# A change to a kernel

A Trainium2 kernel in raw Bass. Each change is traced through the code before it is run; then its result is given, and at the end why.

## The inputs

From the reference program:

~~~python
kernel_name = 'mk_audio_tower_d1_tok_audfeat512_r4_549df8'
~~~

The reference program's inputs, by name, type and shape:

~~~text
x: float32 [32, 1024, 48]
L0_tok_chan_w: float32 [64, 8]
L0_tok_chan_b: float32 [64, 8]
L0_tok_conv_w: float32 [128, 512, 8]
L0_tok_marker: float32 [128]
L0_attn_qkv_w: float32 [384, 128]
L0_attn_qkv_b: float32 [384]
L0_attn_out_w: float32 [128, 128]
L0_attn_out_b: float32 [128]
L0_ffn_Wg: float32 [128, 8]
L0_ffn_bg: float32 [8]
L0_ffn_W1: float32 [8, 128, 128]
L0_ffn_b1: float32 [8, 128]
L0_ffn_W2: float32 [8, 128, 128]
L0_ffn_b2: float32 [8, 128]
~~~

## The kernel

This version passes the check below. Parts that the changes do not touch are left out, as marked.

~~~python
from contextlib import ExitStack
import numpy as np
import concourse.bass as bass
from concourse import mybir
ALU = mybir.AluOpType
ACT = mybir.ActivationFunctionType
F32 = mybir.dt.float32
F32R = mybir.dt.float32r
I32 = mybir.dt.int32
AX = mybir.AxisListType
P = 128
BATCH, T_RAW, CHANS = 32, 1024, 48
PATCH, PER_CHAN, MAX_CHANS = 8, 8, 64
TOKENS = T_RAW // PATCH
HID = 128
HEADS, HD = 8, 16
EXPERTS = 8
KCH = PATCH * CHANS // P
GB = 4
GROUPS = BATCH // GB
GT = GB * TOKENS
TILES = BATCH + 1
MT = BATCH
EPS = 1e-5
SCALE = HD ** -0.5
XSLOTS = 4
EARLY = 5
COLS = {}
def _columns():
    at = 0
# ... lines 31 to 35 left out
        COLS[name] = (at, n)
        at += n
    return at
NCOLS = _columns()
def audio_tower_kernel(nc, xt, convw, consts, wqkv, wo, w1, w2, b2bd, out):
# ... lines 41 to 43 left out
    with ctx:
# ... lines 45 to 48 left out
        cst = sb("cst", [P, NCOLS])
        def const(name):
            at, n = COLS[name]
            return cst[:, at:at + n]
        conv_sb = sb("conv_sb", [P, KCH, PER_CHAN, HID])
        weff = sb("weff", [P, KCH, HID])
        cbw = sb("cbw", [P, KCH, HID])
        ones = sb("ones", [P, P])
        pe_bias = sb("pe_bias", [P, HID])
        x_sb = sb("x_sb", [P, XSLOTS, KCH, GT])
        h = sb("h", [P, TILES, HID])
        stats = sb("stats", [P, TILES, 6])
# ... lines 61 to 63 left out
        wqkv_sb = sb("wqkv_sb", [P, 5, HID])
        wo_sb = sb("wo_sb", [P, HID])
        ident_r = sb("ident_r", [P, P], F32R)
        ones_head = sb("ones_head", [P, 2, 32])
        xn = sb("xn", [P, 2, GB, HID])
        xnT = sb("xnT", [P, 2, GT])
        xnT_m = sb("xnT_m", [P, 1])
# ... lines 71 to 81 left out
        negm = [sb(f"negm{s}", [P, P], F32R) for s in range(2)]
# ... lines 83 to 91 left out
        km_pad = sb("km_pad", [P, P])
# ... lines 93 to 95 left out
        km_stack = sb("km_stack", [P, HEADS // 2, P], F32R)
        qm_shift = sb("qm_shift", [P, 2 * 120 + HEADS])
        vm_heads, bv_wide = cbw[:, 0, :], cbw[:, 1, :]
# ... lines 99 to 106 left out
        w1_sb = conv_flat[:, 0:EXPERTS * HID].rearrange("p (e n) -> p e n", e=EXPERTS)
        w2_sb = conv_flat[:, EXPERTS * HID:2 * EXPERTS * HID].rearrange("p (e n) -> p e n", e=EXPERTS)
        b2_sb = conv_flat[:, 2 * EXPERTS * HID:(2 * EXPERTS + GB) * HID].rearrange("p (b n) -> p b n", b=GB)
# ... lines 110 to 117 left out
        at = TILES * P
# ... lines 119 to 124 left out
        wgrpT = sb("wgrpT", [P, P])
        banks = ctx.enter_context(nc.psum_tensor("banks", [P, 8, 512], F32))
        def bank(n, k=1):
            return banks[:, n:n + k, :].rearrange("p a b -> p (a b)")
        consts_in = sem("consts_in")
        conv_in = sem("conv_in")
        weights_in = sem("weights_in")
        ffn_in = sem("ffn_in")
        x_in = [sem(f"x_in{s}") for s in range(XSLOTS)]
# ... lines 134 to 143 left out
        bias_sum = sem("bias_sum")
        setup_xn = sem("setup_xn")
        stats_done = sem("stats_done")
# ... lines 147 to 149 left out
        pe_bias_done = sem("pe_bias_done")
        weff_done = sem("weff_done")
        tok_done = sem("tok_done")
        h_done = sem("h_done")
# ... lines 154 to 156 left out
        xn_done = sem("xn_done")
        ready = {k: sem(f"{k}_ready") for k in ("xnT", "q", "qp", "k", "kp", "v", "smk", "out")}
        taken = {k: sem(f"{k}_taken") for k in ("xnT", "q", "qp", "k", "kp", "v", "smk", "out")}
        setup_ready = sem("setup_ready")
        setup_taken = sem("setup_taken")
        marker_set = sem("marker_set")
# ... lines 163 to 172 left out
        max_scored = sem("max_scored")
# ... lines 174 to 206 left out
        def groups(eng, step):
            step(0, 0)
            with eng.Fori(1, GROUPS - 4, 2) as g:
# ... lines 210 to 213 left out
        def between(steps, g, e):
            if isinstance(g, int) and g < 3 and e % 3 == 1:
# ... lines 216 to 218 left out
        def ffn_groups(eng, experts):
            for g in range(3):
                experts(g)
            with eng.Fori(3, GROUPS - 1, 1) as g:
                experts(g)
            experts(GROUPS - 1)
            experts(GROUPS, BATCH)
        def part(n):
            return slice(0, EARLY * GB) if n == 0 else slice(EARLY * GB, TILES)
        @block.sync
        def _(sp):
            sp.dma_start(cst[:, :], consts).then_inc(consts_in, 16)
            sp.dma_start(conv_sb[:, :, :, :], convw).then_inc(conv_in, 16)
            for g in range(XSLOTS):
# ... lines 233 to 245 stand in the diff
                    dst = parts_dram[bass.ds(g, 1), which].rearrange("g h a d n -> g a h d n")[0, part]
                    sp.dma_start(dst, split[:, 2 * which + part, :].bitcast(F32)).then_inc(parts_out[which], 16)
            def stack_q(g, s):
                for e in range(2):
                    for j in range(4):
                        row = P // 2 * e + HD * j
                        src = parts_dram[bass.ds(g, 1), 0].rearrange(
                            "g (r e) a d n -> g e a d r n", e=2)[0, e, j // 2]
                        dst = q_stack[s][row:row + HD, e:HEADS:2, :, :].rearrange("p r b t -> p r (b t)")
                        sp.dma_start(dst.bitcast(F32), src).then_inc(q_stacked[s], 16)
            def stack_k(g, s):
                for e in range(2):
                    src = parts_dram[bass.ds(g, 1), 1].rearrange("g (r e) a d n -> g e (a d) r n", e=2)[0, e]
                    for j in range(2):
                        row = P // 2 * e + 2 * HD * j
                        dst = k_stack[s][row:row + 2 * HD, :, :, :].rearrange("p r b t -> p r (b t)")
                        sp.dma_start(dst.bitcast(F32), src).then_inc(k_stacked[s], 16)
            def hold(signal, value):
                sp.wait_ge(signal, value)
                if not isinstance(value, int):
                    sp.sem_inc(sp_held, 1)
            def put_both(g):
                hold(q_split, g + 1)
                put(0, g)
                hold(k_split, g + 1)
                put(1, g)
            def stack_both(g, s, late):
                if late:
                    hold(scored, (g - 1) * GB)
                hold(parts_out[0], (g + 1) * 32)
                stack_q(g, s)
                hold(parts_out[1], (g + 1) * 32)
                stack_k(g, s)
# ... lines 279 to 285 stand in the diff
                    row = P // 2 * e + HD * j
                    sp.dma_start(km_rows[row:row + HD, :],
                                 km_dram.rearrange("(r e) d -> e d r", e=2)[e],
# ... lines 289 to 294 stand in the diff
                put_both(g + 1)
            with sp.Fori(2, GROUPS - 3, 2) as g:
                ahead(g, 0)
                ahead(g + 1, 1)
            ahead(GROUPS - 2, 0)
            stack_both(GROUPS - 1, 1, True)
            def store(g):
                sp.wait_ge(y_taken, (g + 1) * EXPERTS)
                sp.dma_start(out[bass.ds(g * GB, GB), 1:TOKENS + 1, :].rearrange("b t c -> t b c"),
                             h[:, bass.ds(g * GB, GB), :]).then_inc(stored, 16)
            with sp.Fori(0, GROUPS, 1) as g:
                store(g)
            sp.wait_ge(y_taken, (GROUPS + 1) * EXPERTS)
            sp.dma_start(out[:, 0, :], h[0:BATCH, MT, :]).then_inc(stored, 16)
            sp.wait_ge(stored, 16 * (GROUPS + 1))
        @block.gpsimd
        def _(pool):
            def hold(signal, value):
                pool.wait_ge(signal, value)
                if not isinstance(value, int):
# ... lines 315 to 317 left out
            def stage_a(g, s, first):
                hold(xn_done, g + 1)
                if first:
                    pool.wait_ge(marker_set, 1)
                pool.tensor_tensor(h[:, bass.ds(g * GB, GB), :], h[:, bass.ds(g * GB, GB), :],
                                   obias[:, :].rearrange("p (a n) -> p a n", a=1).to_broadcast([P, GB, HID]),
                                   ALU.add).then_inc(h_biased, 1)
                for which, halves in ((0, ("q", "qp")), (1, ("k", "kp"))):
                    x32 = q32[:, :, :] if which == 0 else k_all[:, bass.ds(g * GB, GB), :]
# ... lines 327 to 329 left out
                    hold(taken[halves[0]], g + 1)
                    hold(taken[halves[1]], g + 1)
                    if which == 0 and (not isinstance(g, int) or g >= 1):
                        hold(ready["smk"], g)
                    pool.tensor_tensor(x32, rope_a[:, which], rope_b[:, which],
                                       ALU.add).then_inc(rope_summed, 1)
                    hold(rope_summed, 2 * g + which + 1)
                    if not isinstance(g, int) or g >= 1:
# ... lines 338 to 343 left out
            def keep_v(g, s):
                hold(taken["v"], g + 1)
                pool.tensor_copy(v_all[:, bass.ds(g * GB, GB), :], v_fix[:, s]).then_inc(v_kept, 1)
# ... lines 347 to 352 left out
            def keep(g, s):
                hold(x2t_taken, g + 1)
                pool.tensor_copy(x2T[:, bass.ds(g * GT, GT)], xnT[:, s, :]).then_inc(x2_kept, 1)
            def regroup(g):
                if not isinstance(g, int) or g >= 1:
                    hold(wT_ready, g)
                pool.tensor_copy(wgrp[:, :].rearrange("p (b e) -> p b e", b=GB),
                                 gate[:, bass.ds(g * GB, GB), :]).then_inc(wgrp_done, 1)
# ... lines 361 to 372 left out
            pool.tensor_copy(x2T[:, GROUPS * GT:], xnT[:, 0, 0:P]).then_inc(x2_kept, 1)
# ... lines 374 to 378 left out
        def _(act):
            act.wait_ge(consts_in, 16)
            nc.scalar.copy(ident_r[:, :], const("ident")).then_inc(ident_r_done, 1)
            def take_x2(g):
# ... lines 383 to 387 left out
                nc.scalar.copy(xnT[:, s, :], bank(6)).then_inc(x2t_taken, 1)
            def take_xnT(g, s):
                act.wait_ge(ready["xnT"], g + 1)
                nc.scalar.copy(xnT[:, s, :], bank(6)).then_inc(taken["xnT"], 1)
            def take_v(g, s):
                act.wait_ge(ready["v"], g + 1)
                if not isinstance(g, int) or g >= 2:
                    act.wait_ge(v_kept, g - 1)
                nc.scalar.copy(v_fix[:, s], bank(7).rearrange("p (b n) -> p b n", b=GB)).then_inc(taken["v"], 1)
            def take_smk(g):
                act.wait_ge(ready["smk"], g + 1)
                nc.scalar.copy(smk_sb[:, bass.ds(g * GB, GB), :], bank(7).rearrange("p (b n) -> p b n", b=GB)[:, :, 0:HEADS]
                               ).then_inc(taken["smk"], 1)
            def exps(n, b, late):
# ... lines 402 to 408 left out
                at, _ = COLS["hide_high"]
# ... lines 410 to 442 left out
            def take_last_x2():
# ... lines 444 to 446 left out
                nc.scalar.copy(xnT[:, 0, 0:P], bank(6)[:, 0:P]).then_inc(x2t_taken, 1)
# ... lines 448 to 451 left out
            def gelu(n, e, cols, late):
# ... lines 453 to 455 left out
                else:
                    act.wait_ge(pv_done, BATCH)
                at, _ = COLS["b1"]
                nc.scalar.activation(hid[:, e % 2, 0:cols], bank(e % 2)[:, 0:cols], ACT.Gelu,
                                     bias=cst[:, at + e:at + e + 1]).then_inc(gelu_done, 1)
            def experts(g, cols=GT):
                static = isinstance(g, int)
                rows = GB * EXPERTS if cols == GT else EXPERTS
                for e in range(EXPERTS):
                    gelu(g * EXPERTS + e, e, cols, not static or g >= 1 or e >= 2)
                    if e == 1:
                        act.wait_ge(wT_ready, g + 1)
                        if not static or g >= 1:
                            act.wait_ge(b2_ready, g)
                        nc.scalar.copy(wgrpT[0:rows, 0:min(cols, P)],
                                       bank(5)[0:rows, 0:min(cols, P)]).then_inc(wT_taken, 1)
                    between(BETWEEN, g, e)
            ffn_groups(act, experts)
        @block.vector
        def _(dve):
            v = nc.vector
            links = [0]
            def link(ins):
# ... lines 479 to 533 stand in the diff
                t = [ln_tmp[:, c, 0:n] for c in range(5)]
                y = rstd[:, tiles]
                v.tensor_tensor(t[0], me, mo, ALU.add)
                v.tensor_tensor(t[1], me, mo, ALU.subtract)
                link(v.tensor_tensor(t[2], se, so, ALU.add))
                link(v.tensor_tensor(t[3], t[1], t[1], ALU.mult))
                link(v.scalar_tensor_tensor(out=t[1], in0=t[3], scalar=float(HID) / 4, in1=t[2],
                                            op0=ALU.mult, op1=ALU.add))
                link(v.tensor_scalar(t[4], t[1], 1.0 / HID, EPS, ALU.mult, ALU.add))
                link(v.tensor_scalar(y.bitcast(I32), t[4].bitcast(I32), -0.5, float(0x5f3759df),
                                     ALU.mult, ALU.add))
                for _ in range(3):
                    link(v.tensor_tensor(t[1], y, y, ALU.mult))
                    link(v.scalar_tensor_tensor(out=t[2], in0=t[1], scalar=-0.5, in1=t[4],
                                                op0=ALU.mult, op1=ALU.mult))
                    link(v.scalar_tensor_tensor(out=y, in0=t[2], scalar=1.5, in1=y,
# ... lines 550 to 565 stand in the diff
            v.tensor_tensor(qm[:, 1:2], bank(3)[:, 1:2], cst[:, bias_at + 2:bias_at + 3],
                            ALU.add).then_inc(km_set, 1)
            dve.wait_ge(km_set, 1)
            v.tensor_scalar(km_pad[:, :].rearrange("p (a n) -> p a n", a=4)[:, :, 0:HEADS],
                            const("headmask").rearrange("p (a h) -> p a h", a=1).to_broadcast([P, 4, HEADS]),
                            qm[:, 1:2], None, ALU.mult)
            v.tensor_scalar(qm_shift[:, 120:120 + HEADS], const("headmask"), qm[:, 0:1], None, ALU.mult)
            v.tensor_scalar(qm_tiled[:, :, :],
                            const("headmask").rearrange("p (a h) -> p a h", a=1).to_broadcast([P, 16, HEADS]),
                            qm[:, 0:1], None, ALU.mult)
            v.tensor_copy(vm_row[:, :], bank(3)[0:1, 128:256])
            at, _ = COLS["low_key"]
            low_key = cst[:, at:at + 1]
            link(v.tensor_tensor(vm_heads[:, :], bank(3)[:, 128:256], const("headrows"), ALU.mult))
            v.scalar_tensor_tensor(out=one_parts[:, :], in0=const("headrows"), scalar=low_key,
                                   in1=const("headrows"), op0=ALU.mult, op1=ALU.subtract)
            link(v.tensor_scalar(vm_hid[:, :], vm_heads[:, :], low_key, None, ALU.mult))
            v.tensor_tensor(vm_parts[:, :], vm_hid[:, :], vm_heads[:, :], ALU.subtract)
            at, _ = COLS["parity"]
            for e in range(2):
                v.tensor_scalar(wo_head[:, e, :], wo_sb[:, :], cst[:, at + e:at + e + 1], None, ALU.mult)
# ... lines 587 to 598 stand in the diff
                table = const("cos" if c % 2 == 0 else "sin")
                dst = (rope_a if c % 2 == 0 else rope_b)[:, c // 2]
                dve.wait_ge(ready[name], g + 1)
                if not isinstance(g, int) or g >= 1:
                    dve.wait_ge(rope_summed, 2 * g - 1 + c // 2)
                v.scalar_tensor_tensor(out=dst, in0=bank(bank_of).rearrange("p (b t) -> p b t", b=GB),
                                       scalar=cst[:, bias_at + c:bias_at + c + 1],
                                       in1=table.rearrange("p (a t) -> p a t", a=1).to_broadcast([P, GB, TOKENS]),
                                       op0=ALU.add, op1=ALU.mult).then_inc(taken[name], 1)
            def negmax_of(n, b, s, smk_ready, late):
                dve.wait_ge(max_scored, n + 1)
                v.tensor_reduce(negmax[:, b % 2, :], bank(0, 2).rearrange("p (h t) -> p h t", h=HEADS),
                                AX.X, ALU.max, negate=True).then_inc(row_max, 1)
                dve.wait_ge(row_max, n + 1)
                if smk_ready is not None:
                    dve.wait_ge(taken["smk"], smk_ready)
                if late:
                    dve.wait_ge(scored, n - 1)
                wide = [t.rearrange("p (a h) -> p a h", a=1).to_broadcast([P, 4, HEADS])
                        for t in (smk_sb[:, bass.ds(n, 1), :].rearrange("p a h -> p (a h)"),
                                  negmax[:, b % 2, :])]
                v.scalar_tensor_tensor(out=negm[b % 2][:, :].rearrange("p (a n) -> p a n", a=4)[:, :, 0:HEADS],
                                       in0=wide[0], scalar=-1.0, in1=wide[1], op0=ALU.mult, op1=ALU.min
# ... lines 622 to 626 left out
            def norm(n, b, s):
# ... lines 628 to 631 left out
                v.tensor_tensor(attT[:, s, b], od[:, 0:256].rearrange("p (e t) -> p e t", e=2),
                                rec[:, b % 2:b % 2 + 1, :].to_broadcast([P, 2, TOKENS]),
                                ALU.mult).then_inc(norm_done, 1)
            def take_out(g):
                dve.wait_ge(ready["out"], g + 1)
                dve.wait_ge(h_biased, g + 1)
                v.tensor_tensor(grp(h, g), bank(6).rearrange("p (b n) -> p b n", b=GB), grp(h, g),
                                ALU.add).then_inc(taken["out"], 1)
                dve.wait_ge(taken["out"], g + 2)
                for b in range(GB):
                    ins = v.bn_stats(stats[:, bass.ds(g * GB + b, 1), :].rearrange("p a n -> p (a n)"),
                                     h[:, bass.ds(g * GB + b, 1), :].rearrange("p a n -> p (a n)"))
                ins.then_inc(stats_done, 1)
            def stack_km():
                dve.wait_ge(km_in, 8 * 16)
                low, _ = COLS["low_row"]
                at, _ = COLS["row_parity"]
                link(v.tensor_scalar(km_hid[:, :], km_rows[:, :], cst[:, low:low + 1], None, ALU.mult))
                link(v.tensor_tensor(km_parts[:, :], km_rows[:, :], km_hid[:, :], ALU.subtract))
                for r in range(HEADS // 2):
                    ins = v.tensor_scalar(
                        km_stack[:, r, :].rearrange("p (a n) -> p a n", a=4)[:, :, 2 * r:2 * r + 2],
# ... lines 654 to 666 stand in the diff
            def x2(g):
                s = g % 2
                if g >= 2:
                    dve.wait_ge(x2t_ready, g - 1)
                else:
                    dve.wait_ge(ready["xnT"], GROUPS)
                for b in range(GB):
                    ins = normalize(xn[:, s, b, :], g * GB + b)
                ins.then_inc(x2n_done, 1)
            def take_logits(g, n=GB):
                dve.wait_ge(logits_ready, g + 1)
                v.tensor_tensor(logits[:, g * GB:g * GB + n, :],
                                bank(7)[:, 0:n * P].rearrange("p (b e) -> p b e", b=n)[:, :, 0:EXPERTS],
                                const("bg").rearrange("p (a e) -> p a e", a=1).to_broadcast([P, n, EXPERTS]),
                                ALU.add).then_inc(logits_taken, 1)
            def wide(t):
                n = t.shape[-1]
                return t.rearrange("p (n a) -> p n a", a=1).to_broadcast([P, n, EXPERTS])
            def best(scores, top, pick, tmp, t):
                n = t.stop - t.start
                rank = const("rank").rearrange("p (a e) -> p a e", a=1).to_broadcast([P, n, EXPERTS])
                link(v.tensor_reduce(top, scores, AX.X, ALU.max))
                link(v.tensor_tensor(tmp, scores, wide(top), ALU.is_equal))
                link(v.tensor_tensor(tmp, tmp, rank, ALU.mult))
                link(v.tensor_reduce(gs[:, 7, t], tmp, AX.X, ALU.max))
                link(v.tensor_tensor(pick, tmp, wide(gs[:, 7, t]), ALU.is_equal))
            def gates_up_to_gap(n):
# ... lines 694 to 696 left out
                link(v.scalar_tensor_tensor(out=gt[:, 3, t], in0=gt[:, 0, t], scalar=-3.0e38,
                                            in1=logits[:, t, :], op0=ALU.mult, op1=ALU.add))
                best(gt[:, 3, t], gs[:, 1, t], gt[:, 1, t], gt[:, 2, t], t)
                v.tensor_tensor(gs[:, 2, t], gs[:, 1, t], gs[:, 0, t], ALU.subtract).then_inc(gap_done, 1)
            def gates_from_gap(n):
                t = part(n)
                dve.wait_ge(gap_exp, n + 1)
                link(v.tensor_scalar(gs[:, 4, t], gs[:, 3, t], 1.0, None, ALU.add))
                link(v.reciprocal(gs[:, 5, t], gs[:, 4, t]))
                link(v.tensor_tensor(gs[:, 6, t], gs[:, 5, t], gs[:, 3, t], ALU.mult))
                v.tensor_tensor(gt[:, 2, t], gt[:, 0, t], wide(gs[:, 5, t]), ALU.mult)
                link(v.tensor_tensor(gt[:, 3, t], gt[:, 1, t], wide(gs[:, 6, t]), ALU.mult))
                v.tensor_tensor(gate[:, t, :], gt[:, 2, t], gt[:, 3, t], ALU.add).then_inc(gate_done, 1)
                dve.wait_ge(gate_done, n + 1)
            def dve_step(g, s):
# ... lines 712 to 722 left out
                if static and g == GROUPS - 2:
                    dve.wait_ge(stats_done, GROUPS + g - 1)
# ... lines 725 to 727 left out
                if last:
                    dve.wait_ge(stats_done, GROUPS + g - 1)
# ... lines 730 to 768 left out
            for half in range(2):
                link(v.tensor_reduce(mq[:, half, 0:1], bank(7)[:, 256 * half:256 * half + P + 1], AX.X, ALU.max))
                v.tensor_scalar(mq[:, half, 1:2], mq[:, half, 0:1], -SCALE, None,
                                ALU.mult).then_inc(mq_max, 1)
            gates_from_gap(0)
            def last_scales():
                dve.wait_ge(stats_done, 2 * GROUPS)
                layernorm_scales((GROUPS - 2) * GB, 2 * GB)
                x2(6)
            def marker_norm():
                for half in range(2):
                    dve.wait_ge(mq_exp, half + 1)
                    link(v.reciprocal(mq[:, half, 3:4], mq[:, half, 2:3]))
                    v.tensor_scalar(pmq[:, half, :], pmq[:, half, :], mq[:, half, 3:4], None,
                                    ALU.mult).then_inc(mq_norm, 1)
# ... lines 784 to 788 left out
            def marker_heads():
                dve.wait_ge(mq_step, 4)
                link(v.tensor_tensor(mq_sel[:, :, :],
                                     bank(7)[:, 0:BATCH * HEADS].rearrange("p (b h) -> p b h", b=BATCH),
                                     const("headmask").rearrange("p (a h) -> p a h", a=1)
                                     .to_broadcast([P, BATCH, HEADS]), ALU.mult))
                v.tensor_reduce(attT_m[:, :], mq_sel[:, :, :], AX.X, ALU.add).then_inc(mq_att, 1)
            def marker_residual():
                dve.wait_ge(mq_step, 5)
                link(v.tensor_tensor(h[0:BATCH, MT, :], bank(6)[0:BATCH, 0:HID], h[0:BATCH, MT, :], ALU.add))
                link(v.bn_stats(stats[:, MT, :], h[:, MT, :]))
                layernorm_scales(MT, 1)
                dve.wait_ge(x2t_ready, GROUPS - 1)
                normalize(xn[:, 0, 0, :], MT).then_inc(x2n_done, 1)
# ... lines 803 to 807 left out
            def add_y(m, e, g, tiles, rows):
                dve.wait_ge(y_ready, m + 1)
                for b in range(tiles):
                    t = h[0:rows, bass.ds(g * GB + b, 1), :].rearrange("p a n -> p (a n)")
                    w = gate[0:rows, bass.ds(g * GB + b, 1), e]
                    ins = v.scalar_tensor_tensor(out=t, in0=bank(2 + e % 2)[0:rows, b * P:b * P + P],
                                                 scalar=w, in1=t, op0=ALU.mult, op1=ALU.add)
                ins.then_inc(y_taken, 1)
                dve.wait_ge(y_taken, m + 1)
            def add_experts(g, cols=GT):
                tiles, rows = (GB, P) if cols == GT else (1, BATCH)
                for e in range(EXPERTS):
                    add_y(g * EXPERTS + e, e, g, tiles, rows)
                    between(BETWEEN, g, e)
                    if e == 3:
                        dve.wait_ge(b2_ready, g + 1)
                        t = h[0:rows, bass.ds(g * GB, tiles), :]
                        v.tensor_tensor(t, bank(4)[0:rows, 0:tiles * P].rearrange("p (b n) -> p b n", b=tiles),
                                        t, ALU.add).then_inc(b2_taken, 1)
                        dve.wait_ge(b2_taken, g + 1)
            ffn_groups(dve, add_experts)
        @block.tensor
        def _(pe):
# ... lines 831 to 841 stand in the diff
                for b in range(GB):
                    for j in range(KCH):
# ... lines 844 to 861 stand in the diff
                    pe.wait_ge(taken["kp"], g)
                if not isinstance(g, int) or g >= 3:
                    pe.wait_ge(taken["out"], g - 2)
                for b in range(GB):
                    ins = nc.tensor.transpose(bank(6)[:, b * P:(b + 1) * P], xn[:, s, b, :], ident)
                ins.then_inc(ready["xnT"], 1)
            def project(name, g, s):
                if name in ("q", "qp"):
                    pe.wait_ge(taken["xnT"], g + 1)
                if name == "q" and (not isinstance(g, int) or g >= 1):
                    pe.wait_ge(taken["v"], g)
                if name in ("k", "kp"):
                    pe.wait_ge(taken[{"k": "q", "kp": "qp"}[name]], g + 1)
                c = ("q", "qp", "k", "kp").index(name)
                mm(bank(7 if c % 2 == 0 else 6), wqkv_sb[:, c, :], xnT[:, s, :], start=True,
                   stop=True).then_inc(ready[name], 1)
            def project_v(g, s):
                pe.wait_ge(taken["smk"], g + 1)
                for b in range(GB):
                    ins = mm(bank(7)[:, b * P:(b + 1) * P], xnT[:, s, b * P:(b + 1) * P], wqkv_sb[:, 4, :],
                             start=True, stop=True)
                ins.then_inc(ready["v"], 1)
            def marker_scores(g):
                pe.wait_ge(taken["k"], g + 1)
                pe.wait_ge(q_split, g + 1)
                for b in range(GB):
                    ins = mm(bank(7)[:, b * P:(b + 1) * P], q32[:, b, :], km_pad[:, :],
                             start=True, stop=True)
                ins.then_inc(ready["smk"], 1)
            def project_out(g, s, x2_before=0):
                pe.wait_ge(norm_done, (g + 1) * GB)
                if isinstance(g, int) and g == GROUPS - 1:
                    pe.wait_ge(taken["out"], g + 1)
                elif x2_before:
                    pe.wait_ge(x2t_taken, x2_before)
                else:
                    pe.wait_ge(taken["kp"], g + 4)
                for b in range(GB):
                    for e in range(2):
                        ins = mm(bank(6)[:, b * P:(b + 1) * P], attT[:, s, b, e, :], wo_head[:, e, :],
                                 start=(e == 0), stop=(e == 1))
                ins.then_inc(ready["out"], 1)
# ... lines 904 to 913 left out
            def score(n, b, s):
# ... lines 915 to 918 left out
                for r in range(HEADS // 2):
                    at = r % 2 * 2 * P
# ... lines 921 to 930 left out
                for hd in range(HEADS):
                    ins = mm(mk, km_stack[:, hd // 2, :], q_stack[s][:, hd, b, :], start=False,
                             stop=(hd == HEADS - 1))
                ins.then_inc(scored, 1)
            def weigh(n, b, s):
# ... lines 936 to 938 left out
                mm(od[:, 0:256].rearrange("p (e t) -> p e t", e=2), vm_parts[:, :],
                   pmk_parts[:, b % 2:b % 2 + 1, :].to_broadcast([P, 2, TOKENS]), start=True, stop=False)
                for r in range(HEADS // 2):
                    mm(od[32 * r:32 * r + 32, 0:256], v_fix[:, s, b, 32 * r:32 * r + 32],
                       probs[:, b % 2, 2 * r:2 * r + 2, :].rearrange("p e t -> p (e t)"),
                       start=False, stop=True)
                mm(od[:, 256:384], one_parts[:, :], pmk_parts[:, b % 2, :], start=True, stop=False)
                for e in range(2):
                    for r in range(HEADS // 2):
                        ins = mm(od[32 * r:32 * r + 32, 256:384], ones_head[:, e, :],
                                 probs[:, b % 2, 2 * r + e, :], start=False, stop=(e == 1))
                ins.then_inc(pv_done, 1)
            def x2(g, before=None, count=None):
# ... lines 952 to 957 left out
                for b in range(GB):
                    ins = nc.tensor.transpose(bank(6)[:, b * P:(b + 1) * P], xn[:, s, b, :], ident)
                ins.then_inc(x2t_ready, 1)
            wg_at, _ = COLS["wg"]
            def gate_logits(g, before=None, tiles=GB):
                s = g % 2
                pe.wait_ge(x2t_taken, g + 1)
                if g == 0:
                    pe.wait_ge(taken["v"], GROUPS)
                else:
                    pe.wait_ge(logits_taken, g)
                if before is not None:
                    pe.wait_ge(*before)
                for b in range(tiles):
                    ins = mm(bank(7)[:, b * P:(b + 1) * P], xnT[:, s, b * P:(b + 1) * P],
                             cst[:, wg_at:wg_at + P], start=True, stop=True)
                ins.then_inc(logits_ready, 1)
            def landed(g, s):
# ... lines 976 to 990 stand in the diff
            def step(g, s):
                static = isinstance(g, int)
                first = static and g == 0
                ahead = not (static and g + 2 >= GROUPS)
                last = static and g == GROUPS - 1
                n = g * GB
                score(n, 0, s)
                if not first:
                    weigh(n - 1, GB - 1, 1 - s)
                score_max(n + 2, 2, s, None)
                if ahead:
                    transposes(g + 2, s)
                if not last:
                    project_v(g + 1, 1 - s)
                else:
                    x2(2, taken["out"], g)
# ... lines 1007 to 1009 left out
                if ahead:
                    project("q", g + 2, s)
                    project("qp", g + 2, s)
                elif not last:
                    x2(0, taken["out"], g)
# ... lines 1015 to 1021 left out
                if ahead:
                    project("k", g + 2, s)
                    project("kp", g + 2, s)
# ... lines 1025 to 1044 left out
            for half in range(2):
                at = 256 * half
# ... lines 1047 to 1070 left out
            def marker_out():
                pe.wait_ge(mq_att, 1)
                mm(bank(6)[0:BATCH, 0:HID], attT_m[:, :], wo_sb[:, :], start=True, stop=True).then_inc(mq_step, 1)
            def last_x2():
                pe.wait_ge(x2n_done, GROUPS + 1)
                nc.tensor.transpose(bank(6)[:, 0:P], xn[:, 0, 0, :], ident).then_inc(x2t_ready, 1)
# ... lines 1077 to 1081 left out
            pe.wait_ge(ffn_in, 48)
# ... lines 1083 to 1095 left out
            def gates_up(g, tiles, rows, late):
# ... lines 1097 to 1101 left out
                idn = ident if tiles == GB else cst[0:BATCH, COLS["ident"][0]:COLS["ident"][0] + BATCH]
                mm(bank(5)[0:tiles * EXPERTS, 0:rows], src, idn, start=True, stop=True).then_inc(wT_ready, 1)
# ... lines 1104 to 1131 left out
def kernel(**inputs):
# ... lines 1133 to 1173 left out
    b2bd = np.zeros((P, GB, HID), f)
# ... lines 1175 to 1189 left out
~~~

## The check

Each version is built for the chip and then run in the instruction-level simulator with its race detector on. The run must end, and the outputs must be finite and agree with the reference within bounds. A version can fail by a data race, a semaphore race, a deadlock, NaN or inf, wrong values, a read of memory that it has not written, or a refusal by the build. The simulator fills memory that was never written with NaN and refuses most reads of bytes that still belong to an earlier tile.

## Change 1, to the kernel above

~~~diff
--- before.py
+++ after.py
@@ -233,13 +233,11 @@
                 sp.dma_start(x_sb[:, g, :, :], xt[g]).then_inc(x_in[g], 16)
             sp.dma_start(wqkv_sb[:, :, :], wqkv).then_inc(weights_in, 16)
             sp.dma_start(wo_sb[:, :], wo).then_inc(weights_in, 16)
-            for g in range(XSLOTS, GROUPS):
+            def x_again(g):
                 sp.wait_ge(tok_done, g - XSLOTS + 1)
                 sp.dma_start(x_sb[:, g - XSLOTS, :, :], xt[g]).then_inc(x_in[g - XSLOTS], 16)
-            sp.wait_ge(weff_done, 2)
-            sp.dma_start(w1_sb[:, :, :], w1).then_inc(ffn_in, 16)
-            sp.dma_start(w2_sb[:, :, :], w2).then_inc(ffn_in, 16)
-            sp.dma_start(b2_sb[:, :, :], b2bd).then_inc(ffn_in, 16)
+            x_again(XSLOTS)
+            x_again(XSLOTS + 1)
             sp.wait_ge(pool_memsets, 2)
             def put(which, g):
                 for part in range(2):
@@ -279,7 +277,9 @@
             sp.wait_ge(km_set, 1)
             sp.dma_start(km_dram, qm[:, 1:2]).then_inc(km_out, 16)
             put_both(0)
+            x_again(XSLOTS + 2)
             stack_both(0, 0, False)
+            x_again(XSLOTS + 3)
             sp.wait_ge(km_out, 16)
             for e in range(2):
                 for j in range(4):
@@ -289,6 +289,10 @@
                                  allow_slow_non_contiguous=True).then_inc(km_in, 16)
             put_both(1)
             stack_both(1, 1, False)
+            sp.wait_ge(weff_done, 2)
+            sp.dma_start(w1_sb[:, :, :], w1).then_inc(ffn_in, 16)
+            sp.dma_start(w2_sb[:, :, :], w2).then_inc(ffn_in, 16)
+            sp.dma_start(b2_sb[:, :, :], b2bd).then_inc(ffn_in, 16)
             put_both(2)
             def ahead(g, s):
                 stack_both(g, s, True)
@@ -479,55 +483,6 @@
                 links[0] += 1
                 ins.then_inc(dve_chain, 1)
                 dve.wait_ge(dve_chain, links[0])
-            v.memset(ones[:, :], 1.0).then_inc(h_done, 1)
-            v.memset(km_pad[:, :], 0.0).then_inc(taken["out"], 1)
-            v.memset(qm_shift[:, :], 0.0).then_inc(h_done, 1)
-            v.memset(wgrpT[:, :], 0.0)
-            v.memset(km_stack[:, :, :].bitcast(F32), 0.0)
-            for s in range(2):
-                v.memset(negm[s][:, :].bitcast(F32), 0.0)
-            link(v.memset(ones_head[:, :, :], 0.0))
-            for e in range(2):
-                v.memset(ones_head[:, e, HD * e:HD * e + HD], 1.0)
-            v.memset(h[:, MT, :], 0.0).then_inc(memsets_done, 1)
-            dve.wait_ge(memsets_done, 1)
-            dve.wait_ge(consts_in, 16)
-            dve.wait_ge(conv_in, 16)
-            for table, acc in (("cb", cbw), ("cw", weff)):
-                at, _ = COLS[table]
-                for d in range(PER_CHAN):
-                    for j in range(KCH):
-                        c = at + j * PER_CHAN + d
-                        w = cst[:, c:c + 1]
-                        if d == 0:
-                            ins = v.tensor_scalar(acc[:, j, :], conv_sb[:, j, d, :], w, None, ALU.mult)
-                        else:
-                            ins = v.scalar_tensor_tensor(out=acc[:, j, :], in0=conv_sb[:, j, d, :], scalar=w,
-                                                         in1=acc[:, j, :], op0=ALU.mult, op1=ALU.add)
-                    if d < PER_CHAN - 1:
-                        link(ins)
-                ins.then_inc(weff_done, 1)
-            dve.wait_ge(bias_sum, 1)
-            v.tensor_tensor(pe_bias[:, :], bank(2)[:, 0:HID], const("pe"), ALU.add).then_inc(pe_bias_done, 1)
-            dve.wait_ge(pe_bias_done, 1)
-            at, _ = COLS["marker"]
-            link(v.tensor_copy(h[0:BATCH, MT, :], cst[0:BATCH, at:at + HID]))
-            link(v.bn_stats(stats[:, MT, :], h[:, MT, :]))
-            def grp(t, g):
-                return t[:, bass.ds(g * GB, GB), :]
-            def tok(g, s):
-                dve.wait_ge(tok_done, g + 1)
-                v.tensor_tensor(grp(h, g), bank(s).rearrange("p (b n) -> p b n", b=GB),
-                                pe_bias[:, :].rearrange("p (a n) -> p a n", a=1).to_broadcast([P, GB, HID]),
-                                ALU.add).then_inc(h_done, 1)
-                dve.wait_ge(h_done, g + 3)
-                for b in range(GB):
-                    ins = v.bn_stats(stats[:, bass.ds(g * GB + b, 1), :].rearrange("p a n -> p (a n)"),
-                               h[:, bass.ds(g * GB + b, 1), :].rearrange("p a n -> p (a n)"))
-                ins.then_inc(stats_done, 1)
-            with dve.Fori(0, GROUPS - 1, 2) as g:
-                tok(g, 0)
-                tok(g + 1, 1)
             def layernorm_scales(first, n):
                 tiles = bass.ds(first, n)
                 me, se, mo, so = (stats[:, tiles, c] for c in (1, 2, 4, 5))
@@ -550,16 +505,73 @@
                                                 op0=ALU.add, op1=ALU.mult))
                 link(v.scalar_tensor_tensor(out=shift[:, tiles], in0=t[0], scalar=-0.5, in1=y,
                                             op0=ALU.mult, op1=ALU.mult))
-            dve.wait_ge(stats_done, GROUPS)
-            layernorm_scales(0, TILES)
             def normalize(dst, n):
                 return v.tensor_scalar(dst, h[:, bass.ds(n, 1), :].rearrange("p a n -> p (a n)"),
                                        rstd[:, bass.ds(n, 1)], shift[:, bass.ds(n, 1)], ALU.mult, ALU.add)
+            v.memset(ones[:, :], 1.0).then_inc(h_done, 1)
+            v.memset(km_pad[:, :], 0.0).then_inc(taken["out"], 1)
+            v.memset(qm_shift[:, :], 0.0).then_inc(h_done, 1)
+            v.memset(wgrpT[:, :], 0.0)
+            v.memset(km_stack[:, :, :].bitcast(F32), 0.0)
+            for s in range(2):
+                v.memset(negm[s][:, :].bitcast(F32), 0.0)
+            link(v.memset(ones_head[:, :, :], 0.0))
+            for e in range(2):
+                v.memset(ones_head[:, e, HD * e:HD * e + HD], 1.0)
+            v.memset(h[:, MT, :], 0.0).then_inc(memsets_done, 1)
+            dve.wait_ge(memsets_done, 1)
+            dve.wait_ge(consts_in, 16)
+            at, _ = COLS["marker"]
+            link(v.tensor_copy(h[0:BATCH, MT, :], cst[0:BATCH, at:at + HID]))
+            link(v.bn_stats(stats[:, MT, :], h[:, MT, :]))
+            layernorm_scales(MT, 1)
             normalize(xn[:, 1, 0, :], MT).then_inc(setup_xn, 1)
+            dve.wait_ge(conv_in, 16)
+            for table, acc in (("cw", weff), ("cb", cbw)):
+                at, _ = COLS[table]
+                for d in range(PER_CHAN):
+                    for j in range(KCH):
+                        c = at + j * PER_CHAN + d
+                        w = cst[:, c:c + 1]
+                        if d == 0:
+                            ins = v.tensor_scalar(acc[:, j, :], conv_sb[:, j, d, :], w, None, ALU.mult)
+                        else:
+                            ins = v.scalar_tensor_tensor(out=acc[:, j, :], in0=conv_sb[:, j, d, :], scalar=w,
+                                                         in1=acc[:, j, :], op0=ALU.mult, op1=ALU.add)
+                    if d < PER_CHAN - 1:
+                        link(ins)
+                ins.then_inc(weff_done, 1)
+            dve.wait_ge(bias_sum, 1)
+            v.tensor_tensor(pe_bias[:, :], bank(2)[:, 0:HID], const("pe"), ALU.add).then_inc(pe_bias_done, 1)
+            dve.wait_ge(pe_bias_done, 1)
+            def grp(t, g):
+                return t[:, bass.ds(g * GB, GB), :]
+            def make_xn(g, s):
+                if not isinstance(g, int) or g >= 2:
+                    dve.wait_ge(ready["xnT"], g - 1)
+                for b in range(GB):
+                    ins = normalize(xn[:, s, b, :], g * GB + b)
+                ins.then_inc(xn_done, 1)
+            def tok(g, s):
+                dve.wait_ge(tok_done, g + 1)
+                v.tensor_tensor(grp(h, g), bank(s).rearrange("p (b n) -> p b n", b=GB),
+                                pe_bias[:, :].rearrange("p (a n) -> p a n", a=1).to_broadcast([P, GB, HID]),
+                                ALU.add).then_inc(h_done, 1)
+                dve.wait_ge(h_done, g + 3)
+                for b in range(GB):
+                    ins = v.bn_stats(stats[:, bass.ds(g * GB + b, 1), :].rearrange("p a n -> p (a n)"),
+                               h[:, bass.ds(g * GB + b, 1), :].rearrange("p a n -> p (a n)"))
+                ins.then_inc(stats_done, 1)
+            tok(0, 0)
+            tok(1, 1)
+            dve.wait_ge(stats_done, 2)
+            layernorm_scales(0, 2 * GB)
+            make_xn(0, 0)
+            make_xn(1, 1)
             dve.wait_ge(setup_ready, 1)
             v.tensor_copy(xnT_m[:, :], bank(3)[:, 0:1]).then_inc(setup_taken, 1)
             bias_at, _ = COLS["bias"]
-            v.tensor_scalar(bv_wide[:, :], ones[:, :], cst[:, bias_at + 4:bias_at + 5], None,
+            v.tensor_scalar(bv_wide, ones[:, :], cst[:, bias_at + 4:bias_at + 5], None,
                             ALU.mult).then_inc(setup_taken, 1)
             dve.wait_ge(setup_ready, 2)
             v.tensor_tensor(qm[:, 0:1], bank(3)[:, 0:1], cst[:, bias_at:bias_at + 1], ALU.add)
@@ -587,12 +599,6 @@
             v.tensor_tensor(obias[:, :], bank(3)[:, 256:384], const("ob"), ALU.add).then_inc(marker_set, 1)
             dve.wait_ge(marker_set, 1)
             v.tensor_tensor(h[0:BATCH, MT, :], h[0:BATCH, MT, :], obias[0:BATCH, :], ALU.add)
-            def make_xn(g, s):
-                if not isinstance(g, int) or g >= 2:
-                    dve.wait_ge(ready["xnT"], g - 1)
-                for b in range(GB):
-                    ins = normalize(xn[:, s, b, :], g * GB + b)
-                ins.then_inc(xn_done, 1)
             def take(name, g):
                 c = ("q", "qp", "k", "kp").index(name)
                 bank_of = {"q": 7, "qp": 6, "k": 7, "kp": 6}[name]
@@ -654,13 +660,23 @@
                         cst[:, at:at + 2].rearrange("p (a e) -> p a e", a=1).to_broadcast([P, 4, 2]),
                         km_parts[:, r:r + 1].bitcast(F32), None, ALU.mult)
                 ins.then_inc(km_stacked, 1)
-            make_xn(0, 0)
-            make_xn(1, 1)
-            for name in ("q", "qp", "k", "kp"):
-                take(name, 0)
+            tok(2, 0)
+            take("q", 0)
+            take("qp", 0)
+            tok(3, 1)
+            take("k", 0)
+            take("kp", 0)
+            tok(4, 0)
+            tok(5, 1)
+            take("q", 1)
+            take("qp", 1)
+            tok(6, 0)
+            take("k", 1)
+            take("kp", 1)
+            tok(7, 1)
+            dve.wait_ge(stats_done, GROUPS)
+            layernorm_scales(2 * GB, BATCH - 2 * GB)
             make_xn(2, 0)
-            for name in ("q", "qp", "k", "kp"):
-                take(name, 1)
             stack_km()
             negmax_of(0, 0, 0, 1, False)
             negmax_of(1, 1, 0, None, False)
@@ -831,11 +847,10 @@
             mm = nc.tensor.matmul
             pe.wait_ge(memsets_done, 1)
             pe.wait_ge(consts_in, 16)
+            ident = const("ident")
+            pe.wait_ge(setup_xn, 1)
+            nc.tensor.transpose(bank(3)[:, 0:P], xn[:, 1, 0, :], ident).then_inc(setup_ready, 1)
             pe.wait_ge(weff_done, 1)
-            for j in range(KCH):
-                ins = mm(bank(2)[:, 0:HID], ones[:, :], cbw[:, j, :], start=(j == 0), stop=(j == KCH - 1))
-            ins.then_inc(bias_sum, 1)
-            pe.wait_ge(weff_done, 2)
             def tok(g, slot, landed):
                 pe.wait_ge(x_in[slot], landed)
                 pe.wait_ge(h_done, g + 1)
@@ -844,18 +859,21 @@
                         ins = mm(bank(slot % 2)[:, b * P:(b + 1) * P], x_sb[:, slot, j, b * P:(b + 1) * P],
                                  weff[:, j, :], start=(j == 0), stop=(j == KCH - 1))
                 ins.then_inc(tok_done, 1)
-            with pe.Fori(0, GROUPS - XSLOTS + 1, XSLOTS) as g:
-                for slot in range(XSLOTS):
-                    tok(g + slot, slot, g * (16 // XSLOTS) + 16)
-            ident = const("ident")
-            pe.wait_ge(setup_xn, 1)
-            nc.tensor.transpose(bank(3)[:, 0:P], xn[:, 1, 0, :], ident).then_inc(setup_ready, 1)
-            pe.wait_ge(setup_taken, 2)
-            pe.wait_ge(weights_in, 32)
-            mm(bank(3)[:, 0:1], wqkv_sb[:, 0, :], xnT_m[:, 0:1], start=True, stop=True)
-            mm(bank(3)[:, 1:2], wqkv_sb[:, 2, :], xnT_m[:, 0:1], start=True, stop=True)
-            mm(bank(3)[:, 128:256], xnT_m[:, 0:1].to_broadcast([P, P]), wqkv_sb[:, 4, :], start=True, stop=True)
-            mm(bank(3)[:, 256:384], bv_wide[:, :], wo_sb[:, :], start=True, stop=True).then_inc(setup_ready, 1)
+            def tok_static(g):
+                tok(g, g % XSLOTS, 16 * (g // XSLOTS + 1))
+            tok_static(0)
+            tok_static(1)
+            pe.wait_ge(weff_done, 2)
+            for j in range(KCH):
+                ins = mm(bank(2)[:, 0:HID], ones[:, :], cbw[:, j, :], start=(j == 0), stop=(j == KCH - 1))
+            ins.then_inc(bias_sum, 1)
+            def setup():
+                pe.wait_ge(setup_taken, 2)
+                pe.wait_ge(weights_in, 32)
+                mm(bank(3)[:, 0:1], wqkv_sb[:, 0, :], xnT_m[:, 0:1], start=True, stop=True)
+                mm(bank(3)[:, 1:2], wqkv_sb[:, 2, :], xnT_m[:, 0:1], start=True, stop=True)
+                mm(bank(3)[:, 128:256], xnT_m[:, 0:1].to_broadcast([P, P]), wqkv_sb[:, 4, :], start=True, stop=True)
+                mm(bank(3)[:, 256:384], bv_wide, wo_sb[:, :], start=True, stop=True).then_inc(setup_ready, 1)
             def transposes(g, s):
                 pe.wait_ge(xn_done, g + 1)
                 if not isinstance(g, int) or g >= 1:
@@ -976,15 +994,26 @@
                 if isinstance(g, int):
                     return 16 * NQ * (g // 2 + 1), 16 * NK * (g // 2 + 1)
                 return (g - s) * (8 * NQ) + 16 * NQ, (g - s) * (8 * NK) + 16 * NK
+            tok_static(2)
+            setup()
+            transposes(0, 0)
+            tok_static(3)
+            project("q", 0, 0)
+            project("qp", 0, 0)
+            tok_static(4)
+            project("k", 0, 0)
+            project("kp", 0, 0)
+            tok_static(5)
+            pe.wait_ge(marker_set, 1)
+            marker_scores(0)
+            project_v(0, 0)
+            transposes(1, 1)
+            tok_static(6)
+            for name in ("q", "qp", "k", "kp"):
+                project(name, 1, 1)
+            tok_static(7)
+            marker_scores(1)
             pe.wait_ge(ident_r_done, 1)
-            pe.wait_ge(marker_set, 1)
-            for g in range(2):
-                transposes(g, g)
-                for name in ("q", "qp", "k", "kp"):
-                    project(name, g, g)
-                marker_scores(g)
-                if g == 0:
-                    project_v(0, 0)
             score_max(0, 0, 0, landed(0, 0))
             score_max(1, 1, 0, None)
             pe.wait_ge(km_stacked, 1)
~~~

### Trace

1. Hunks in the diff's order.
 - sync: `x_again(4)` and `x_again(5)` stay early. `x_again(6)` follows `put_both(0)`, and `x_again(7)` follows `stack_both(0, 0, False)`. The three `ffn_in` loads move behind `stack_both(1, 1, False)`.
 - vector, removed block: memsets, weff/cbw and the `tok` loop leave their place ahead of `layernorm_scales`.
 - vector, added block: the marker tile is normalised first (`xn[:, 1, 0, :]`, `setup_xn`). Then come weff and cbw in the order cw, cb, then pe_bias, `tok(0)`, `tok(1)`, scales for tiles 0..7, and `make_xn` 0 and 1.
 - vector: `make_xn` moves up. `tok(2..7)` interleave with `take` of groups 0 and 1, then come the scales for tiles 8..31.
 - tensor: the marker transpose goes first. `tok_static(0)` and `(1)` precede the bias sum (bank 2), and `setup()` uses bank 3.
 - tensor: `tok_static(2..7)` (banks 0 and 1) interleave with transposes and projections (banks 6 and 7), followed by `marker_scores(1)` and `score_max(0, ...)`.

2. Input slots. `x_again(g)` waits `tok_done >= g - 3`: 1, 2, 3, 4 for g = 4..7, each being the last read of that slot. `tok_static(g)` waits 16 * (g // 4 + 1): 16 for g = 0..3, 32 for 4..7. An `x_in[slot]` can pass 16 only after the `tok` that waited for 16 has incremented `tok_done`. Data and semaphore are ordered in every slot.

3. The FFN loads overwrite `conv_sb` through `conv_flat`. `sp.wait_ge(weff_done, 2)` travels with them, and both tables increment it once, whichever comes first. PE still waits `ffn_in` 48. PE reads weff after `weff_done` 1, now the cw table, and cbw after 2, now cb. The swap agrees on both sides.

4. Does the marker's early normalise read unwritten scales? `bn_stats(stats[:, MT, :])` is linked, `layernorm_scales(MT, 1)` ends in a link on `shift`, and `h[:, MT, :]` was memset under `memsets_done` and filled under a link. Tiles 0..7 get scales after `stats_done` 2 and tiles 8..31 after 8: `2 * GB` = 8, `BATCH - 2 * GB` = 24, so 8 + 24 + 1 = 33 = TILES.

5. `make_xn(1, 1)` overwrites `xn[:, 1, 0, :]`, which PE's marker transpose reads, and it now stands before `dve.wait_ge(setup_ready, 1)`. The transpose precedes `tok_static(0)` on PE, and DVE has waited `tok_done` 1 and `bias_sum` 1. The Trainium skill's TensorE page states that matmuls start and end in program order, and a transpose is a matmul there. The transpose has therefore finished.

6. `bv_wide` is `cbw[:, 1, :]`. DVE writes it after waiting `bias_sum` 1, so PE's reads of cbw have ended.

7. Deadlock, by hand.
 - `tok_static(g)` waits `h_done >= g + 1`. The two memsets give 2 and DVE `tok(k)` gives k + 3, so PE tok 4 needs DVE tok 2, tok 5 needs tok 3, tok 6 needs tok 4, and tok 7 needs tok 5.
 - PE runs: tok2, setup, T0, tok3, q0, qp0, tok4, k0, kp0, tok5, smk0, v0, T1, tok6, q1..kp1, tok7, smk1.
 - DVE runs: tok2, q0, qp0, tok3, k0, kp0, tok4, tok5, q1, qp1, tok6, k1, kp1, tok7. Each DVE wait meets a PE item that is already free to issue.
 - tok6 needs `x_again(6)`, which sits behind `k_split` 1. That follows from kp0 and Pool, with no need for PE's tok6. tok7 needs the group 0 stacks, fed only by the group 0 parts. No cycle appears in the printed lines.

8. Pool adds `obias` to h of group 0 or 1 after `xn_done` g + 1, that is, after the statistics and normalise of that group. DVE's later `tok` calls write other groups. `take("k", 1)` waits `rope_summed` 2, as before.

9. Banks 6 and 7 keep their chain: T1 waits `taken["kp"]` 1, q1 waits `taken["v"]` 1, and k waits `taken["q"]`.

10. Banks 0 and 1. Before the change, PE passed `pe.wait_ge(setup_xn, 1)` after all eight `tok` calls, and DVE raised it behind `dve.wait_ge(stats_done, GROUPS)`. That covered every DVE read of banks 0 and 1 before any score. Now `setup_xn` is raised before `tok(0)`. What then orders DVE's `tok(7, 1)`, which reads `bank(s)` = bank 1, before `score_max(0, 0, 0, landed(0, 0))`? `negmax_of` reads `bank(0, 2)` after `max_scored`, so that scoring writes banks 0 and 1.

11. PE's waits between tok 7 and the score:
 - tok 7 itself waits `h_done` 8, which is DVE tok 5;
 - `marker_scores(1)` waits `taken["k"]` 2, which follows DVE tok 6 and clears bank 0, and `q_split` 2, which follows takes q1 and qp1;
 - `ident_r_done` 1 comes from the start of ACT;
 - `landed(0, 0)` gives stack counts for group 0, whose DMAs follow from the parts of group 0.
 DVE's `tok(7, 1)` comes after `take("kp", 1)`, and its `h_done` increment (10) is awaited by none of these. The `km_stacked` wait, which would cover it, stands after both `score_max` calls.

12. The body of `score_max` is left out and unchanged. The printed calls pass it only the stack counts, and for n = 0 there is no earlier row maximum to wait for. On the printed lines, PE's write of bank 1 and DVE's read of bank 1 are unordered. The Trainium skill's PSUM page says that two engines on one bank and quadrant at once are a collision, which the hardware does not arbitrate.

13. Weighing. Slots, scales, the marker transpose and the wait graph close. The handover of bank 1 from tok 7 to the first score lost its wait when `setup_xn` moved forward. In time the DVE read would probably come first, since the group stacks are slow, but a detector that follows ordering should report it. The forecast is a data race on bank 1; a hidden wait inside `score_max` is the main way it could pass.

Verdict before the run: it fails with a data race (chance of passing: 27 in 100).

### Result

The version failed with a data race.

~~~text
PsumBankConflict: PSUM bank conflict (core 0): DVE READ(banks) and the earlier PE WRITE(banks) both use PSUM bank 1, partitions 0-31, and nothing orders them: the earlier instruction is PE instruction #140 and engine DVE is only synchronized with PE instructions through #128.
Prior Instruction I-3043 :  PE Matmult out=[dt.float32@banks_set+896:[[4096, 128], [1, 128]]] in=[dt.float32r@k_stack0_set+1536:[[2048, 128], [1, 128]], dt.float32r@q_stack0_set+3584:[[4096, 128], [1, 128]]] start_tensor_calc=True stop_tensor_calc=True tile_size=(128, 128) tile_position=(0, 0)  update:S[max_scored]++1
Current Instruction I-1278 : DVE TensorTensor wait:S[tok_done]>=8 out=[dt.float32@h_set+3584:[[4224, 128], [1, 512]]] in=[dt.float32@banks_set+512:[[4096, 128], [1, 512]], dt.float32@pe_bias_set:[[128, 128], [0, 4], [1, 128]]] op=AluOpType.add  update:S[h_done]++1
~~~

## Why change 1 failed

Another version passed the same check. Against the failing version:

~~~diff
--- before.py
+++ after.py
@@ -1014,6 +1014,7 @@
             tok_static(7)
             marker_scores(1)
             pe.wait_ge(ident_r_done, 1)
+            pe.wait_ge(h_done, GROUPS + 2)
             score_max(0, 0, 0, landed(0, 0))
             score_max(1, 1, 0, None)
             pe.wait_ge(km_stacked, 1)
~~~

DVE's `tok(7, 1)` reads PSUM bank 1, the address `banks_set+512`, after `wait:S[tok_done]>=8`. PE then scores into the same bank. The named write starts at `banks_set+896`, column 384 of bank 1, and carries the `max_scored` increment, so it ends a `score_max`.

In the passing kernel, PE ran all eight `tok` calls and then passed `pe.wait_ge(setup_xn, 1)`. DVE raised `setup_xn` only after `dve.wait_ge(stats_done, GROUPS)`, so every DVE read of banks 0 and 1 had ended. The change raises `setup_xn` before `tok(0, 0)` and puts `tok(7, 1)` after `take("kp", 1)`. PE's printed waits before the score reach only `taken["k"]` 2, which covers `tok(6, 0)`. `km_stacked` would cover `tok(7, 1)`, but it is awaited after both `score_max` calls. The message lists the score write as the earlier access.

The repair `pe.wait_ge(h_done, GROUPS + 2)` waits for 10: two memsets plus eight `tok` increments. The read completes before the first score, which is a cure and not a silencing.

The rule comes from the message and the Trainium skill's PSUM page: two engines on one bank and quadrant at once collide, unarbitrated. A chip would be harmed if they overlap, and a score written first also destroys the tokens of group 7 (not run).

The trace in hindsight. The forecast was right, by the real cause. Steps 10 and 11 decided it: they found the lost `setup_xn` cover and counted that the `h_done` increment to 10 is awaited by none of PE's waits between tok 7 and the score. That is exactly the value the repair waits for.

Step 13 is false in "In time the DVE read would probably come first": the message lists the PE write as the earlier instruction. The other counts hold on recount: waits 1 to 4, 8 + 24 + 1 = 33, and `h_done` 8 at PE tok 7.

Step 12 rested on the left-out body of `score_max`. The result settles that no wait there covers `tok(7, 1)`. The near version passes, which settles in the simulator the doubts closed in steps 2 to 9. The trace named no second fault.

To carry over. When a wait moves earlier so that setup work can overlap, list every buffer handover that wait covered by accident. Here that means each PSUM bank the other engine still reads when its next writer starts.
